# A change to a kernel

A Trainium2 kernel in raw Bass. Each change is traced through the code before it is run; then its result is given, and at the end why.

## The inputs

From the reference program:

~~~python
kernel_name = 'mk_xattn_seq_d1_seqx_r8_237627'
_drawn_inputs = setup_inputs
def setup_inputs(seed: int=0):
    np.random.seed(seed)
    _w = jnp.asarray
    def _rec_inputs():
        import jax
        import jax.numpy as jnp
        _rk = jax.random.key(seed)
        x = -0.0002928 + 1 * jax.random.normal(jax.random.fold_in(_rk, 1), (64, 64, 256), jnp.float32)
        _lenS = 64 - jax.random.randint(jax.random.fold_in(_rk, 7), (64,), 0, max(1, 64 // 4) + 1, jnp.int32)
        _lenS2 = 64 - jax.random.randint(jax.random.fold_in(_rk, 8), (64,), 0, max(1, 64 // 4) + 1, jnp.int32)
        _ctx_2048P = jax.random.normal(jax.random.fold_in(_rk, 11), (64, 16, 256), jnp.float32)
        _ctx_2048c = jax.random.dirichlet(jax.random.fold_in(_rk, 511), 0.3 * jnp.ones((16,), jnp.float32), (64, 64))
        _ctx_2048t = jnp.einsum('bsk,bkd->bsd', _ctx_2048c, _ctx_2048P)
        _ctx_2048t = _ctx_2048t * jax.lax.rsqrt(jnp.mean(jnp.square(_ctx_2048t)) + 1e-12) * 0.953939
        ctx_2048 = -1.39393e-06 + 0.999914 * (_ctx_2048t + 0.3 * jax.random.normal(jax.random.fold_in(_rk, 611), (64, 64, 256), jnp.float32))
        return (x, ctx_2048)
    x, ctx_2048 = _rec_inputs()
    def _L0_xattn_setup():
        import jax, jax.numpy as jnp
        import numpy as np
        N, C, S, S2, H, CTX = (4, 64, 256, 256, 8, 64)
        EPS = 1e-05
        key = jax.random.key(seed)
        ks = jax.random.split(key, 6)
        sd = lambda fan: 1.0 / np.sqrt(fan)
        return {'input': jax.random.normal(ks[0], (N, C, S), jnp.float32), 'context': jax.random.normal(ks[1], (N, CTX, S2), jnp.float32), 'gamma': jnp.ones((C,), jnp.float32), 'beta': jnp.zeros((C,), jnp.float32), 'Wq': jax.random.normal(ks[2], (C * H, C), jnp.float32) * sd(C), 'bq': jnp.zeros((C * H,), jnp.float32), 'Wkv': jax.random.normal(ks[3], (C * H * 2, CTX), jnp.float32) * sd(CTX), 'bkv': jnp.zeros((C * H * 2,), jnp.float32), 'Wo': jax.random.normal(ks[4], (C, C * H), jnp.float32) * sd(C * H), 'bo': jnp.zeros((C,), jnp.float32)}
    _L0_xattn_all = _L0_xattn_setup()
    _L0_xattn_in = {k: v for k, v in _L0_xattn_all.items() if k in ('gamma', 'beta', 'Wq', 'bq', 'Wkv', 'bkv', 'Wo', 'bo')}
    del _L0_xattn_all
    return {'x': x, 'ctx_2048': ctx_2048, 'L0_xattn_gamma': _L0_xattn_in['gamma'], 'L0_xattn_beta': _L0_xattn_in['beta'], 'L0_xattn_Wq': _L0_xattn_in['Wq'], 'L0_xattn_bq': _L0_xattn_in['bq'], 'L0_xattn_Wkv': _L0_xattn_in['Wkv'], 'L0_xattn_bkv': _L0_xattn_in['bkv'], 'L0_xattn_Wo': _L0_xattn_in['Wo'], 'L0_xattn_bo': _L0_xattn_in['bo']}
def setup_inputs(seed=0):
    import zlib
    import numpy as np
    out = dict(_drawn_inputs(seed))
    spreads = {'L0_xattn_gamma': (1.0, 0.2),
     'L0_xattn_beta': (0.0, 0.1),
     'L0_xattn_bq': (0.0, 0.1),
     'L0_xattn_bkv': (0.0, 0.1),
     'L0_xattn_bo': (0.0, 0.1)}
    factors = {}
    for name, (base, spread) in spreads.items():
        noise = np.random.default_rng([zlib.crc32(name.encode()), seed]).standard_normal(out[name].shape)
        drawn = base * np.exp(spread * noise) if base else spread * noise
        out[name] = jnp.asarray(drawn.astype(out[name].dtype))
    for name, factor in factors.items():
        out[name] = (out[name] * factor).astype(out[name].dtype)
    return out
~~~

## The kernel

This version passes the check below. Lines that stand in the diff are not repeated here, as marked.

~~~python
from contextlib import ExitStack
import concourse.bass as bass
from concourse import mybir
F32 = mybir.dt.float32
F32R = mybir.dt.float32r
ALU = mybir.AluOpType
ACT = mybir.ActivationFunctionType
AX = mybir.AxisListType
B, C, S = 64, 64, 256
K, CK = 256, 64
H = 8
EPS = 1e-5
SCALE = float(C) ** -0.5
PS = 2
NPAIR = B // PS
UNITS = PS * H
# ... lines 17 to 55 stand in the diff
    def shift(self, n):
        return Pair(self.j, self.c + n)
    def exists(self):
        return not isinstance(self.j, int) or 0 <= self.c < NPAIR
    def first(self):
        return isinstance(self.j, int) and self.c == 0
    def parity(self):
        return self.c % 2
    def count(self, per_pair, k):
        return self.j * (2 * per_pair) + (per_pair * self.c + k)
    def dma_count(self, k):
        return self.j * 16 + 16 * (self.c // 2 + k)
    def rows(self):
        return self.j * (2 * PS) + PS * self.c
def of_step(pair, item):
    return (pair.shift(item // UNITS), item % UNITS)
def work(pair, order):
    for at, kind, item in in_order(order):
        owner = pair.shift(-int(at // UNITS))
        if owner.exists():
            yield kind, item, owner
def wait(eng, sem, value):
    if not isinstance(value, int) or value > 0:
        eng.wait_ge(sem, value)
def on_both_halves(vector):
    return vector.unsqueeze(0).broadcast_to([2, C])
def walk(eng, steps):
    steps(Pair(0, -1))
    steps(Pair(0, 0))
    with eng.Fori(0, (NPAIR - 2) // 2) as j:
        steps(Pair(j, 1))
        steps(Pair(j, 2))
    steps(Pair(0, NPAIR - 1))
    steps(Pair(0, NPAIR))
def build(nc, x, ctx, gamma, beta, Wq, bq, Wkv, bkv, Wo, bo, out):
    stack = ExitStack()
    with stack:
        def sb(name, shape, dt=F32):
            return stack.enter_context(nc.sbuf_tensor(name, shape, dt))
        def pb(name, shape):
            return stack.enter_context(nc.psum_tensor(name, shape, F32))
        def sem(name):
            return stack.enter_context(nc.semaphore(name))
        wq2 = sb("wq2", [128, HP, 2, C])
        wk = sb("wk", [128, HP, CK])
        wv2 = sb("wv2", [128, HP, 2, CK])
        wo = sb("wo", [C, H * C])
        bq_col = sb("bq_col", [128, HP])
        bv_col = sb("bv_col", [128, HP])
        bo2 = sb("bo2", [128, 1])
        gamma2 = sb("gamma2", [128, 1])
        beta_col = sb("beta_col", [C, 1])
# ... lines 108 to 121 stand in the diff
        minus_half = sb("minus_half", [128, PS])
        x2 = [sb(f"x2_{i}", [128, PS, S]) for i in range(2)]
        c2 = [sb(f"c2_{i}", [128, PS, K]) for i in range(2)]
        x_res = [sb(f"x_res_{i}", [128, S]) for i in range(2)]
        moments = sb("moments", [128, PS, 6])
        mean_var = sb("mean_var", [128, PS, 2])
        mean = sb("mean", [128, PS])
        centred = sb("centred", [128, PS])
        squared = sb("squared", [128, PS])
        spread = sb("spread", [128, PS])
# ... lines 132 to 151 stand in the diff
        qk_loaded = sem("qk_loaded")
        weights_loaded = sem("weights_loaded")
        x_loaded = [sem(f"x_loaded_{i}") for i in range(2)]
        c_loaded = [sem(f"c_loaded_{i}") for i in range(2)]
        x_res_loaded = [sem(f"x_res_loaded_{i}") for i in range(2)]
        y_free = [sem(f"y_free_{i}") for i in range(2)]
        consts_ready = sem("consts_ready")
        w_mm = sem("w_mm")
        w_act = sem("w_act")
        w_dve = sem("w_dve")
        moments_ready = sem("moments_ready")
        mean_var_ready = sem("mean_var_ready")
        mean_summed = sem("mean_summed")
        centred_ready = sem("centred_ready")
        squared_ready = sem("squared_ready")
        spread_ready = sem("spread_ready")
        var_summed = sem("var_summed")
# ... lines 169 to 182 stand in the diff
        recip_ready = sem("recip_ready")
        probs_ready = sem("probs_ready")
        probs_turned = sem("probs_turned")
        probs_t_act = sem("probs_t_act")
        probs_t_dve = sem("probs_t_dve")
        values_summed = sem("values_summed")
        values_ready = sem("values_ready")
        attended = sem("attended")
        y_ready = sem("y_ready")
        ACT_EVACS = [u for u in range(UNITS) if u not in DVE_EVACS]
        def probs_t_wait(eng, pair, unit):
            if unit in DVE_EVACS:
                order = sorted(DVE_EVACS)
                wait(eng, probs_t_dve, pair.count(len(order), order.index(unit) + 1))
            else:
                wait(eng, probs_t_act, pair.count(len(ACT_EVACS), ACT_EVACS.index(unit) + 1))
        qk_weights = [(gamma2[:, :], on_both_halves(gamma))] + [
            (wq2[:, :, i, :], Wq.rearrange("(p r) c -> r p c", r=128)) for i in range(2)]
        out_weights = [(wo[:, :], Wo), (bv_col[:, :], bkv[H * C:2 * H * C].rearrange("(p r) -> r p", r=128)),
                       (bo2[:, :], on_both_halves(bo))]
        k_weights = [(wk[:, :, :], Wkv[0:H * C, :].rearrange("(p r) c -> r p c", r=128))]
        v_weights = [(beta_col[:, :], beta.unsqueeze(1)), (bq_col[:, :], bq.rearrange("(p r) -> r p", r=128))] + [
            (wv2[:, :, i, :], Wkv[H * C:2 * H * C, :].rearrange("(p r) c -> r p c", r=128)) for i in range(2)]
        QK_DMAS = len(qk_weights) + len(k_weights)
        OTHER_DMAS = len(out_weights) + len(v_weights)
        def load_weights(eng, weights, loaded):
            for dst, src in weights:
                eng.dma_start(dst, src, allow_slow_non_contiguous=True).then_inc(loaded, 16)
        block = stack.enter_context(nc.Block())
        @block.sync
        def _(sync):
            def load_x(pair, row):
                p = pair.parity()
                src = x[bass.ds(row, PS), :, :].rearrange("s c q -> c s q")
                for half in range(2):
                    sync.dma_start(x2[p][64 * half:64 * half + 64, :, :], src).then_inc(x_loaded[p], 16)
            def load_c(pair, row):
                p = pair.parity()
                src = ctx[bass.ds(row, PS), :, :].rearrange("s c q -> c s q")
                for half in range(2):
                    sync.dma_start(c2[p][64 * half:64 * half + 64, :, :], src).then_inc(c_loaded[p], 16)
            load_x(Pair(0, 0), 0)
            for p in range(2):
                sync.sem_inc(y_free[p], 16)
            load_weights(sync, k_weights, qk_loaded)
            load_c(Pair(0, 0), 0)
            load_weights(sync, v_weights, weights_loaded)
            load_x(Pair(0, 1), 2)
            load_c(Pair(0, 1), 2)
# ... lines 232 to 266 stand in the diff
                steps(Pair(j, 1))
                steps(Pair(j, 2))
            for c in range(NPAIR - 3, NPAIR + 1):
                steps(Pair(0, c))
            for p in range(2):
                sync.wait_ge(y_free[p], 16 * (NPAIR // 2 + 1))
        @block.tensor
        def _(pe):
            def query_key_products():
# ... lines 276 to 282 stand in the diff
                for p in range(HP):
                    mm = pe.transpose(turned[0][:, C * p:C * p + C], wo[:, 128 * p:128 * p + 128], ident[0:64, 0:64])
                mm.then_inc(w_mm, 1)
                pe.wait_ge(w_act, 3)
                for p in range(HP):
                    pe.matmul(turned[1][:, p:p + 1], qk[0:64, 2 * p:2 * p + 2, :], beta_col[:, :], start=True, stop=True)
                for p in range(HP):
                    for r in (0, 64):
# ... lines 291 to 300 stand in the diff
                                   wv2[r:r + 64, h // 2, :, :], wo_t2[r:r + 64, h // 2, 0, :], start=True, stop=True)
                mm.then_inc(w_mm, 1)
                for p in range(HP):
# ... lines 304 to 345 stand in the diff
                if owner.exists():
                    probs_t_wait(pe, owner, v)
                for kt in range(KT):
                    for qt in range(QT):
# ... lines 350 to 383 stand in the diff
                wait(pe, spread_ready, pair.count(1, 1))
                pe.matmul(misc[:, PS:2 * PS], ones[:, :], spread[:, :], start=True, stop=True
# ... lines 386 to 404 stand in the diff
                        sum_spreads(owner)
            pe.wait_ge(consts_ready, 4)
            walk(pe, steps)
        @block.scalar
        def _(act):
            def query_key_steps():
                act.wait_ge(qk_loaded, 16 * QK_DMAS)
# ... lines 412 to 426 stand in the diff
                    act.copy(u_t[:, i::2, :], turned[i][:, 0:HP * C].rearrange("r (p c) -> r p c", p=HP)
                             ).then_inc(w_act, 1)
            def copy_turned(pair, unit):
# ... lines 430 to 466 stand in the diff
                        copy_turned(owner, item)
                    else:
                        copy_values(owner, item)
            load_weights(act, qk_weights, qk_loaded)
            load_weights(act, out_weights, weights_loaded)
            walk(act, steps)
        @block.vector
        def _(dve):
            def query_key_steps():
# ... lines 476 to 523 stand in the diff
                for s in range(PS):
                    dve.bn_stats(moments[:, s, :], x2[p][:, s, :]).then_inc(moments_ready, 1)
            def channel_mean_var(pair):
                for s in range(PS):
                    dve.bn_aggr(mean_var[:, s, :], moments[:, s, :]).then_inc(mean_var_ready, 1)
            def channel_spread(pair):
                wait(dve, mean_summed, pair.count(1, 1))
                dve.tensor_copy(mean[:, :], misc[:, 0:PS]).then_inc(centred_ready, 1)
                dve.tensor_tensor(centred[:, :], mean_var[:, :, 0], misc[:, 0:PS], ALU.subtract
                                  ).then_inc(centred_ready, 1)
                wait(dve, centred_ready, pair.count(2, 2))
                dve.tensor_tensor(squared[:, :], centred[:, :], centred[:, :], ALU.mult).then_inc(squared_ready, 1)
                wait(dve, squared_ready, pair.count(1, 1))
                dve.tensor_tensor(spread[:, :], squared[:, :], mean_var[:, :, 1], ALU.add).then_inc(spread_ready, 1)
            def sample_variance(pair):
                wait(dve, var_summed, pair.count(1, 1))
                dve.tensor_scalar(variance[:, :], misc[:, PS:2 * PS], EPS, None, ALU.add).then_inc(variance_ready, 1)
# ... lines 541 to 573 stand in the diff
                        row_max(owner, item)
                    elif kind == "recip":
                        reciprocal(owner, item)
                    elif kind == "moments":
                        channel_moments(owner)
                        wait(dve, moments_ready, owner.count(2, 2))
                    elif kind == "mean_var":
                        channel_mean_var(owner)
                    elif kind == "spread":
                        channel_spread(owner)
                    elif kind == "sample_var":
# ... lines 585 to 592 stand in the diff
        @block.gpsimd
        def _(pool):
            pool.memset(ident[:, :], 0.0).then_inc(consts_ready, 1)
            pool.memset(ones[:, :], 1.0 / 128).then_inc(consts_ready, 1)
            pool.memset(minus_half[:, :], -0.5).then_inc(consts_ready, 1)
            pool.wait_ge(consts_ready, 3)
            pool.affine_select(out=ident[:, :], in_=ident[:, :], compare_op=ALU.not_equal, fill=1.0, base=0,
                               pattern=[[-1, 128]], channel_multiplier=1).then_inc(consts_ready, 1)
            def divide(pair, unit):
                wait(pool, recip_ready, pair.count(UNITS, unit + 1))
                p = probs[:, unit % PROBS, :, :]
                pool.tensor_tensor(p, p, recip[:, unit, :].unsqueeze(2).broadcast_to([128, QT, K]), ALU.mult
                                   ).then_inc(probs_ready, 1)
# ... lines 606 to 641 stand in the diff
    import numpy as np
    import concourse.bacc as bacc
    from concourse.bass_utils import run_bass_kernel_spmd
    nc = bacc.Bacc("TRN2", target_bir_lowering=False, num_devices=1)
    arrays, args = {}, []
    for name in _INS:
        a = np.ascontiguousarray(inputs[name])
        arrays[f"in_{name}"] = a
        args.append(nc.dram_tensor(f"in_{name}", a.shape, mybir.dt.from_np(a.dtype), kind="ExternalInput").ap())
    args.append(nc.dram_tensor("out", (B, C, S), F32, kind="ExternalOutput").ap())
    build(nc, *args)
    r = run_bass_kernel_spmd(nc, [arrays], core_ids=[0])
    return r.results[0]["out"]
~~~

## The check

Each version is built for the chip and then run in the instruction-level simulator with its race detector on. The run must end, and the outputs must be finite and agree with the reference within bounds. A version can fail by a data race, a semaphore race, a deadlock, NaN or inf, wrong values, a read of memory that it has not written, or a refusal by the build. The simulator fills memory that was never written with NaN and refuses most reads of bytes that still belong to an earlier tile.

## Change 1, to the kernel above

~~~diff
--- before.py
+++ after.py
@@ -17,39 +17,41 @@
 QT = S // 128
 KT = K // 128
 HP = H // 2
-FILL_BANKS = 4
+FILL_PAIRS = 2
 PT_BANKS = 2
 PROBS = 8
 PROBS_T = 8
 DVE_EVACS = frozenset(range(0, UNITS, 2))
 def every(kind, at, count, distance=1.0):
     return [(at + distance * i, kind, i) for i in range(count)]
-PROJ, VALUES, DISTANCE = -8.57, -4.16, 1.87
-PE_ORDER = (every("scores", -3.69, UNITS) + every("proj", PROJ, HP, 4) + every("turn", 1.26, UNITS)
-            + every("attend", 4.1, H, PS) + every("values", VALUES, PS * KT, DISTANCE)
+STEPS = UNITS // 2
+SCORES, PROJ, VALUES = -3.7, -8.5, -5.6
+PE_ORDER = (every("scores", SCORES, STEPS, 2) + [(PROJ, "proj", 0), (PROJ + 4.9, "proj", 1)] + every("turn", 1.26, UNITS)
+            + every("attend", 6.1, HP, 4) + every("values", VALUES, KT, 4)
             + [(-13.42, "mean", 0), (-11.99, "var", 0)])
-ACT_ORDER = (every("t_hi", PROJ + 0.21, HP, 4) + every("exp", -2.39, UNITS)
+ACT_ORDER = ([(PROJ + 0.4, "t_even", 0), (PROJ + 5.4, "t_even", 1)] + every("exp", -2.39, UNITS)
              + [work for work in every("copy", 1.27, UNITS) if work[2] not in DVE_EVACS]
-             + every("values", VALUES + 0.38, PS * KT, DISTANCE))
-DVE_ORDER = (every("t_lo", PROJ + 1.08, HP, 4) + every("max", -3.24, UNITS) + every("recip", -1.98, UNITS)
+             + [(VALUES + 1.1, "values", 0), (VALUES + 5.0, "values", 1)])
+DVE_ORDER = ([(PROJ + 0.6, "t_odd", 0), (PROJ + 5.6, "t_odd", 1)] + every("max", -3.24, UNITS) + every("recip", -1.98, UNITS)
              + [work for work in every("copy", 0.93, UNITS) if work[2] in DVE_EVACS]
              + [(-15.75, "moments", 0), (-14.01, "mean_var", 0), (-13.2, "spread", 0),
-                (-12.47, "sample_var", 0), (-11.46, "norm", 0), (-7.73, "c_hi", 0), (18.63, "result", 0)])
-POOL_ORDER = every("divide", -1.67, UNITS) + [(-12.79, "root", 0), (-11.54, "x_lo", 0), (-7.21, "c_lo", 0)]
-SYNC_ORDER = (every("t_hi", PROJ + 0.21 + 0.5, HP, 4) + every("t_lo", PROJ + 1.08 + 1.0, HP, 4)
-              + [(-11.46 + 1.0, "load_x", 0), (-7.21 + 2.0, "load_c", 0), (8.5, "residual", 0),
-                 (18.63 + 1.0, "store", 0)])
+                (-12.47, "sample_var", 0), (-11.46, "norm", 0), (20.63, "result", 0)])
+POOL_ORDER = every("divide", -1.67, UNITS) + [(-12.79, "root", 0)]
+SYNC_ORDER = [(-11.46 + 1.0, "load_x", 0), (SCORES + 2 * STEPS - 0.5, "load_c", 0), (10.5, "residual", 0),
+              (20.63 + 1.0, "store", 0)]
 def in_order(order):
     return sorted(order, key=lambda work: work[0] % UNITS)
 _kinds = [_kind for _, _kind, _ in in_order(DVE_ORDER)]
 assert _kinds[(_kinds.index("moments") + 1) % len(_kinds)] != "mean_var"
-FILLS = [(_kind, _item, _at) for _at, _kind, _item in in_order(PE_ORDER) if _kind in ("scores", "proj")]
+FILLS = [(_kind, _item, _at) for _at, _kind, _item in in_order(PE_ORDER) if _kind in ("scores", "proj", "values")]
 NFILL = len(FILLS)
-assert NFILL % FILL_BANKS == 0
+assert NFILL % FILL_PAIRS == 0
 def fill_of(kind, item):
     return [f[:2] for f in FILLS].index((kind, item))
-def bank_of(kind, item):
-    return fill_of(kind, item) % FILL_BANKS
+def banks_of(kind, item):
+    return fill_of(kind, item) % FILL_PAIRS
+def unit_of(head, sample):
+    return 4 * (head // 2) + 2 * sample + head % 2
 class Pair:
     def __init__(self, j, c):
         self.j, self.c = j, c
@@ -108,14 +110,10 @@
         gamma_scaled = sb("gamma_scaled", [128, 1])
         qk = sb("qk", [128, H, CK])
         qk_gamma = sb("qk_gamma", [128, H, CK])
-        w_straight = sb("w_straight", [128, H, CK], F32R)
-        w_crossed = sb("w_crossed", [128, H, CK], F32R)
         d_part = sb("d_part", [128, HP])
         d_col = sb("d_col", [128, HP])
         wo_t2 = sb("wo_t2", [128, HP, 2, C])
         u_t = sb("u_t", [128, H, C])
-        u_straight = sb("u_straight", [128, H, C], F32R)
-        u_crossed = sb("u_crossed", [128, H, C], F32R)
         out_bias = sb("out_bias", [128, 1])
         ident = sb("ident", [128, 128])
         ones = sb("ones", [128, 128])
@@ -132,20 +130,15 @@
         variance = sb("variance", [128, PS])
         rstd = sb("rstd", [128, PS])
         xhat = [sb(f"xhat_{i}", [128, PS, S]) for i in range(2)]
-        x_stack = [sb(f"x_stack_{i}", [128, PS, S], F32R) for i in range(2)]
-        c_straight = [sb(f"c_straight_{i}", [128, PS, K], F32R) for i in range(2)]
-        c_crossed = [sb(f"c_crossed_{i}", [128, PS, K], F32R) for i in range(2)]
         values = [sb(f"values_{i}", [128, PS, KT, H, C]) for i in range(2)]
-        t_up = sb("t_up", [128, HP, PS, S], F32R)
-        t_low = sb("t_low", [128, HP, PS, S], F32R)
-        t_stack = sb("t_stack", [128, H, PS, S], F32R)
+        t = sb("t", [128, HP, PS, S])
         neg_max = sb("neg_max", [128, UNITS, QT])
         denom = sb("denom", [128, UNITS, QT])
         recip = sb("recip", [128, UNITS, QT])
         probs = sb("probs", [128, PROBS, QT, K])
         probs_t = sb("probs_t", [128, PROBS_T, KT, S])
         y = [sb(f"y_{i}", [128, S]) for i in range(2)]
-        fill = [pb(f"fill_{i}", [128, 512]) for i in range(FILL_BANKS)]
+        fill = [pb(f"fill_{i}", [128, 2, 512]) for i in range(FILL_PAIRS)]
         turned = [pb(f"turned_{i}", [128, 512]) for i in range(PT_BANKS)]
         out_bank = pb("out_bank", [128, 512])
         misc = pb("misc", [128, 512])
@@ -169,14 +162,9 @@
         variance_ready = sem("variance_ready")
         rstd_ready = sem("rstd_ready")
         xhat_ready = sem("xhat_ready")
-        x_hi_ready = sem("x_hi_ready")
-        x_stack_ready = sem("x_stack_ready")
-        c_hi_ready = sem("c_hi_ready")
-        c_lo_ready = sem("c_lo_ready")
         projected = sem("projected")
-        t_hi_ready = sem("t_hi_ready")
-        t_lo_ready = sem("t_lo_ready")
-        t_stacked = [sem(f"t_stacked_{i}") for i in range(HP)]
+        t_even_ready = sem("t_even_ready")
+        t_odd_ready = sem("t_odd_ready")
         scored = sem("scored")
         max_ready = sem("max_ready")
         exp_ready = sem("exp_ready")
@@ -232,35 +220,24 @@
             def steps(pair):
                 rows = {}
                 for kind, item, owner in work(pair, SYNC_ORDER):
-                    if kind not in ("t_hi", "t_lo"):
-                        row = (owner.shift(2) if kind.startswith("load") else owner).rows()
-                        rows[kind] = row if isinstance(row, int) else sync.snap(row)
+                    row = (owner.shift(2) if kind.startswith("load") else owner).rows()
+                    rows[kind] = row if isinstance(row, int) else sync.snap(row)
                 for kind, item, owner in work(pair, SYNC_ORDER):
                     p = owner.parity()
                     if kind == "load_x" and owner.shift(2).exists():
                         wait(sync, xhat_ready, owner.count(2, 2))
                         load_x(owner.shift(2), rows[kind])
                     elif kind == "load_c" and owner.shift(2).exists():
-                        wait(sync, c_lo_ready, owner.count(2, 2))
+                        wait(sync, scored, owner.count(STEPS, STEPS))
                         load_c(owner.shift(2), rows[kind])
                     elif kind == "residual":
-                        wait(sync, attended, owner.count(H, 1 - H))
+                        wait(sync, attended, owner.count(HP, 1 - HP))
                         sync.dma_start(x_res[p][:, :], x[bass.ds(rows[kind], PS), :, :].rearrange("s c q -> (s c) q")
                                        ).then_inc(x_res_loaded[p], 16)
                     elif kind == "store":
                         wait(sync, y_ready, owner.count(1, 1))
                         sync.dma_start(out[bass.ds(rows[kind], PS), :, :].rearrange("s c q -> (s c) q"),
                                        y[p][:, :]).then_inc(y_free[p], 16)
-                    elif kind == "t_hi":
-                        wait(sync, t_hi_ready, owner.count(HP, item + 1))
-                        for o in range(2):
-                            sync.dma_start(t_stack[0:64, 2 * item + o, :, :].bitcast(F32),
-                                           t_up[64 * o:64 * o + 64, item, :, :].bitcast(F32)).then_inc(t_stacked[item], 16)
-                    elif kind == "t_lo":
-                        wait(sync, t_lo_ready, owner.count(HP, item + 1))
-                        for o in range(2):
-                            sync.dma_start(t_stack[64:128, 2 * item + o, :, :].bitcast(F32),
-                                           t_low[64 * o:64 * o + 64, item, :, :].bitcast(F32)).then_inc(t_stacked[item], 16)
             for c in (-1, 0):
                 steps(Pair(0, c))
             with sync.Fori(0, (NPAIR - 4) // 2) as j:
@@ -276,7 +253,7 @@
                 pe.wait_ge(qk_loaded, 16 * QK_DMAS)
                 for h in range(H):
                     r = 64 * (h % 2)
-                    mm = pe.matmul(fill[h % 2][:, CK * (h // 2):CK * (h // 2) + CK],
+                    mm = pe.matmul(fill[0][:, h % 2, CK * (h // 2):CK * (h // 2) + CK],
                                    wq2[r:r + 64, h // 2, :, :], wk[r:r + 64, h // 2, :], start=True, stop=True)
                 mm.then_inc(w_mm, 1)
                 pe.wait_ge(weights_loaded, 16 * OTHER_DMAS)
@@ -291,10 +268,10 @@
                         mm = pe.matmul(turned[1][r:r + 64, HP + p:HP + p + 1], wk[r:r + 64, p, :],
                                        bq_col[r:r + 64, p:p + 1], start=True, stop=True)
                 mm.then_inc(w_mm, 1)
-                pe.wait_ge(w_dve, 4)
+                pe.wait_ge(w_dve, 1)
             def output_value_products():
-                pe.wait_ge(w_act, 6)
-                pe.wait_ge(w_dve, 6)
+                pe.wait_ge(w_act, 5)
+                pe.wait_ge(w_dve, 3)
                 for h in range(H):
                     r = 64 * (h % 2)
                     mm = pe.matmul(turned[h % 2][:, C * (h // 2):C * (h // 2) + C],
@@ -304,42 +281,59 @@
                     mm = pe.matmul(out_bank[:, 0:1], wo_t2[:, p, :, :], bv_col[:, p:p + 1],
                                    start=(p == 0), stop=(p == HP - 1))
                 mm.then_inc(w_mm, 1)
-            def free_bank(pair, k):
-                k -= FILL_BANKS
-                if k < 0:
-                    pair, k = pair.shift(-1), k + NFILL
-                kind, item, step = FILLS[k]
-                owner = pair.shift(-int(step // UNITS))
-                if owner.exists():
-                    if kind == "scores":
-                        wait(pe, exp_ready, owner.count(UNITS, item + 1))
-                    else:
-                        wait(pe, t_lo_ready, owner.count(HP, item + 1))
-            def scores(pair, v, bank):
-                h, s, p = v // PS, v % PS, pair.parity()
+            def free_banks(pair, k):
+                for back in range(FILL_PAIRS, NFILL + 1, FILL_PAIRS):
+                    kind, item, step = FILLS[(k - back) % NFILL]
+                    owner = pair.shift(-(back > k) - int(step // UNITS))
+                    if owner.exists():
+                        if kind == "scores":
+                            wait(pe, exp_ready, owner.count(UNITS, 2 * item + 2))
+                        elif kind == "proj":
+                            wait(pe, t_even_ready, owner.count(HP // 2, item + 1))
+                            wait(pe, t_odd_ready, owner.count(HP // 2, item + 1))
+                        else:
+                            wait(pe, values_ready, owner.count(KT, item + 1))
+                        break
+            def scores(pair, step, banks):
+                hp, s, p = step // PS, step % PS, pair.parity()
                 for qt in range(QT):
-                    lhs = t_stack[:, h, s, 128 * qt:128 * qt + 128]
-                    dst = bank[:, K * qt:K * qt + K]
-                    pe.matmul(dst, lhs, c_straight[p][:, s, :], start=True, stop=False)
-                    mm = pe.matmul(dst, lhs, c_crossed[p][:, s, :], start=False, stop=True)
+                    for o in range(2):
+                        r = 64 * o
+                        mm = pe.matmul(banks[:, o, K * qt:K * qt + K], t[r:r + 64, hp, s, 128 * qt:128 * qt + 128],
+                                       c2[p][r:r + 64, s, :], start=True, stop=True)
                 mm.then_inc(scored, 1)
-            def project(pair, hp, bank):
-                xs = x_stack[pair.parity()][:, :, :]
-                pe.matmul(bank[:, :], w_straight[:, 2 * hp:2 * hp + 2, :], xs, start=True, stop=False)
-                pe.matmul(bank[:, :], w_crossed[:, 2 * hp:2 * hp + 2, :], xs, start=False, stop=True).then_inc(projected, 1)
-            def fill_bank(pair, kind, item, owner):
+            def project(pair, i, banks):
+                for o in range(2):
+                    r = 64 * o
+                    hp = 2 * i + o
+                    mm = pe.matmul(banks[:, o, :], qk_gamma[r:r + 64, 2 * hp:2 * hp + 2, :],
+                                   xhat[pair.parity()][r:r + 64, :, :], start=True, stop=True)
+                mm.then_inc(projected, 1)
+            def make_values(pair, kt, banks):
+                for s in range(PS):
+                    r = 64 * s
+                    mm = pe.matmul(banks[:, s, :], c2[pair.parity()][r:r + 64, s, 128 * kt:128 * kt + 128],
+                                   u_t[r:r + 64, :, :], start=True, stop=True)
+                mm.then_inc(values_summed, 1)
+            def fill_banks(pair, kind, item, owner):
                 k = fill_of(kind, item)
-                free_bank(pair, k)
+                free_banks(pair, k)
+                banks = fill[k % FILL_PAIRS]
                 if kind == "scores":
+                    if item % (2 * PS) == 0:
+                        wait(pe, t_even_ready, owner.count(HP // 2, item // (2 * PS) + 1))
+                        wait(pe, t_odd_ready, owner.count(HP // 2, item // (2 * PS) + 1))
+                    scores(owner, item, banks)
+                elif kind == "proj":
                     if item == 0:
-                        wait(pe, c_lo_ready, owner.count(2, 2))
-                    if item % (2 * PS) == 0:
-                        wait(pe, t_stacked[item // (2 * PS)], owner.count(64, 64))
-                    scores(owner, item, fill[k % FILL_BANKS])
+                        wait(pe, xhat_ready, owner.count(2, 2))
+                    project(owner, item, banks)
                 else:
                     if item == 0:
-                        wait(pe, x_stack_ready, owner.count(1, 1))
-                    project(owner, item, fill[k % FILL_BANKS])
+                        wait(pe, c_loaded[owner.parity()], owner.dma_count(1) * 2)
+                        if owner.first():
+                            pe.wait_ge(w_act, 7)
+                    make_values(owner, item, banks)
             def turn_probs(pair, unit):
                 wait(pe, probs_ready, pair.count(UNITS, unit + 1))
                 owner, v = of_step(pair, unit - PT_BANKS)
@@ -350,34 +344,22 @@
                         mm = pe.transpose(turned[unit % PT_BANKS][:, S * kt + 128 * qt:S * kt + 128 * qt + 128],
                                           probs[:, unit % PROBS, qt, 128 * kt:128 * kt + 128], ident[:, :])
                 mm.then_inc(probs_turned, 1)
-            def attend(pair, h):
-                units = [PS * h + s for s in range(PS)]
-                for unit in units:
+            def attend(pair, hp):
+                for unit in (4 * hp + 2, 4 * hp + 3):
                     probs_t_wait(pe, pair, unit)
-                if h == 0:
-                    wait(pe, values_ready, pair.count(PS * KT, PS * KT))
+                if hp == 0:
+                    wait(pe, values_ready, pair.count(KT, KT))
                     wait(pe, y_ready, pair.count(1, 0))
-                for kt in range(KT):
-                    for s in range(PS):
-                        mm = pe.matmul(out_bank[64 * s:64 * s + 64, 0:S], values[pair.parity()][:, s, kt, h, :],
-                                       probs_t[:, units[s] % PROBS_T, kt, :],
-                                       start=(h == 0 and kt == 0), stop=(h == H - 1 and kt == KT - 1))
+                for h in (2 * hp, 2 * hp + 1):
+                    for kt in range(KT):
+                        for s in range(PS):
+                            mm = pe.matmul(out_bank[64 * s:64 * s + 64, 0:S], values[pair.parity()][:, s, kt, h, :],
+                                           probs_t[:, unit_of(h, s) % PROBS_T, kt, :],
+                                           start=(h == 0 and kt == 0), stop=(h == H - 1 and kt == KT - 1))
                 mm.then_inc(attended, 1)
-            def make_values(pair, i):
-                s, kt = i // KT, i % KT
-                if i == 0:
-                    wait(pe, c_lo_ready, pair.count(2, 2))
-                    wait(pe, variance_ready, pair.count(1, 1))
-                    if pair.first():
-                        pe.wait_ge(w_dve, W_DVE)
-                else:
-                    wait(pe, values_ready, pair.count(PS * KT, i))
-                lhs = c_straight[pair.parity()][:, s, 128 * kt:128 * kt + 128]
-                pe.matmul(misc[:, :], lhs, u_straight[:, :, :], start=True, stop=False)
-                pe.matmul(misc[:, :], lhs, u_crossed[:, :, :], start=False, stop=True).then_inc(values_summed, 1)
             def sum_means(pair):
                 wait(pe, mean_var_ready, pair.count(2, 2))
-                wait(pe, values_ready, pair.count(PS * KT, 0))
+                wait(pe, variance_ready, pair.count(1, 0))
                 pe.matmul(misc[:, 0:PS], ones[:, :], mean_var[:, :, 0], start=True, stop=True
                           ).then_inc(mean_summed, 1)
             def sum_spreads(pair):
@@ -386,19 +368,17 @@
                           ).then_inc(var_summed, 1)
             def steps(pair):
                 for kind, item, owner in work(pair, PE_ORDER):
-                    if kind == "proj" and owner.first():
-                        if item == 0:
+                    if owner.first() and item == 0:
+                        if kind == "proj":
                             query_key_products()
-                        elif item == 1:
+                        elif kind == "values":
                             output_value_products()
-                    if kind in ("scores", "proj"):
-                        fill_bank(pair, kind, item, owner)
+                    if kind in ("scores", "proj", "values"):
+                        fill_banks(pair, kind, item, owner)
                     elif kind == "turn":
                         turn_probs(owner, item)
                     elif kind == "attend":
                         attend(owner, item)
-                    elif kind == "values":
-                        make_values(owner, item)
                     elif kind == "mean":
                         sum_means(owner)
                     else:
@@ -412,15 +392,13 @@
                 act.mul(gamma_scaled[:, :], gamma2[:, :], SCALE).then_inc(w_act, 1)
                 act.wait_ge(w_mm, 1)
                 for i in range(2):
-                    act.copy(qk[:, i::2, :], fill[i][:, 0:HP * CK].rearrange("r (p c) -> r p c", p=HP)
+                    act.copy(qk[:, i::2, :], fill[0][:, i, 0:HP * CK].rearrange("r (p c) -> r p c", p=HP)
                              ).then_inc(w_act, 1)
-                act.wait_ge(w_dve, 1)
-                act.copy(w_crossed[:, :, :], qk_gamma[:, :, :]).then_inc(w_act, 1)
                 act.wait_ge(w_mm, 2)
                 for i in range(2):
                     act.copy(wo_t2[:, :, i, :], turned[0][:, 0:HP * C].rearrange("r (p c) -> r p c", p=HP)
                              ).then_inc(w_act, 1)
-                act.wait_ge(w_dve, 6)
+                act.wait_ge(w_dve, 3)
             def output_value_steps():
                 act.wait_ge(w_mm, 4)
                 for i in range(2):
@@ -430,37 +408,38 @@
                 wait(act, probs_turned, pair.count(UNITS, unit + 1))
                 owner, older = of_step(pair, unit - PROBS_T)
                 if owner.exists():
-                    wait(act, attended, owner.count(H, older // PS + 1))
+                    wait(act, attended, owner.count(HP, older // (2 * PS) + 1))
                 act.copy(probs_t[:, unit % PROBS_T, :, :], turned[unit % PT_BANKS][:, :]
                          ).then_inc(probs_t_act, 1)
             def exponentials(pair, unit):
-                bank = fill[bank_of("scores", unit)]
+                bank = fill[banks_of("scores", unit // 2)][:, unit % 2, :]
                 wait(act, max_ready, pair.count(UNITS, unit + 1))
                 wait(act, probs_turned, pair.count(UNITS, unit + 1 - PROBS))
                 for qt in range(QT):
                     ins = act.activation(probs[:, unit % PROBS, qt, :], bank[:, K * qt:K * qt + K], ACT.Exp,
                                          bias=neg_max[:, unit, qt:qt + 1], accum_out=denom[:, unit, qt:qt + 1])
                 ins.then_inc(exp_ready, 1)
-            def t_hi(pair, hp):
-                wait(act, projected, pair.count(HP, hp + 1))
+            def t_even(pair, i):
+                wait(act, projected, pair.count(HP // 2, i + 1))
                 if pair.shift(-1).exists():
-                    wait(act, scored, pair.shift(-1).count(UNITS, 2 * PS * (hp + 1)))
-                act.activation(t_up[:, hp, :, :], fill[bank_of("proj", hp)][:, :], ACT.Identity,
-                               bias=d_col[:, hp:hp + 1]).then_inc(t_hi_ready, 1)
-            def copy_values(pair, i):
-                wait(act, values_summed, pair.count(PS * KT, i + 1))
-                if i == 0:
-                    wait(act, attended, pair.count(H, -H))
-                act.copy(values[pair.parity()][:, i // KT, i % KT, :, :], misc[:, :]).then_inc(values_ready, 1)
+                    wait(act, scored, pair.shift(-1).count(STEPS, 2 * PS * (i + 1)))
+                act.activation(t[:, 2 * i, :, :], fill[banks_of("proj", i)][:, 0, :], ACT.Identity,
+                               bias=d_col[:, 2 * i:2 * i + 1]).then_inc(t_even_ready, 1)
+            def copy_values(pair, kt):
+                wait(act, values_summed, pair.count(KT, kt + 1))
+                if kt == 0:
+                    wait(act, attended, pair.count(HP, -HP))
+                act.copy(values[pair.parity()][:, :, kt, :, :], fill[banks_of("values", kt)][:, :, :]
+                         ).then_inc(values_ready, 1)
             def steps(pair):
                 for kind, item, owner in work(pair, ACT_ORDER):
-                    if kind == "t_hi" and owner.first():
-                        if item == 0:
+                    if owner.first() and item == 0:
+                        if kind == "t_even":
                             query_key_steps()
-                        elif item == 1:
+                        elif kind == "values":
                             output_value_steps()
-                    if kind == "t_hi":
-                        t_hi(owner, item)
+                    if kind == "t_even":
+                        t_even(owner, item)
                     elif kind == "exp":
                         exponentials(owner, item)
                     elif kind == "copy":
@@ -476,48 +455,36 @@
                 dve.wait_ge(w_act, 3)
                 dve.tensor_scalar(qk_gamma[:, :, :], qk[:, :, :], gamma_scaled[:, 0:1], None, ALU.mult
                                   ).then_inc(w_dve, 1)
-                dve.wait_ge(w_dve, 1)
-                dve.tensor_copy(w_straight[:, :, :], qk_gamma[:, :, :]).then_inc(w_dve, 1)
-                dve.wait_ge(w_dve, 2)
-                dve.wait_ge(w_act, 4)
-                for w, r in ((w_straight, 64), (w_crossed, 0)):
-                    dve.tensor_tensor(w[r:r + 64, :, :], qk_gamma[r:r + 64, :, :], w[r:r + 64, :, :].bitcast(F32),
-                                      ALU.subtract).then_inc(w_dve, 1)
                 dve.wait_ge(w_mm, 3)
                 dve.tensor_scalar(d_part[:, :], turned[1][:, 0:HP], SCALE, None, ALU.mult).then_inc(w_dve, 1)
-                dve.wait_ge(w_dve, 5)
+                dve.wait_ge(w_dve, 2)
                 dve.scalar_tensor_tensor(out=d_col[:, :], in0=turned[1][:, HP:2 * HP], scalar=SCALE, in1=d_part[:, :],
                                          op0=ALU.mult, op1=ALU.add).then_inc(w_dve, 1)
+                dve.wait_ge(w_dve, 3)
             def output_value_steps():
-                dve.wait_ge(w_act, 8)
-                dve.tensor_copy(u_straight[:, :, :], u_t[:, :, :]).then_inc(w_dve, 1)
-                dve.tensor_copy(u_crossed[:, :, :], u_t[:, :, :]).then_inc(w_dve, 1)
-                dve.wait_ge(w_dve, 8)
-                for u, r in ((u_straight, 64), (u_crossed, 0)):
-                    dve.tensor_tensor(u[r:r + 64, :, :], u_t[r:r + 64, :, :], u[r:r + 64, :, :].bitcast(F32),
-                                      ALU.subtract).then_inc(w_dve, 1)
                 dve.wait_ge(w_mm, 5)
                 dve.tensor_tensor(out_bias[:, :], out_bank[:, 0:1], bo2[:, :], ALU.add).then_inc(w_dve, 1)
             def copy_turned(pair, unit):
                 wait(dve, probs_turned, pair.count(UNITS, unit + 1))
                 owner, older = of_step(pair, unit - PROBS_T)
                 if owner.exists():
-                    wait(dve, attended, owner.count(H, older // PS + 1))
+                    wait(dve, attended, owner.count(HP, older // (2 * PS) + 1))
                 dve.tensor_copy(probs_t[:, unit % PROBS_T, :, :], turned[unit % PT_BANKS][:, :]
                                 ).then_inc(probs_t_dve, 1)
             def row_max(pair, unit):
-                wait(dve, scored, pair.count(UNITS, unit + 1))
+                wait(dve, scored, pair.count(STEPS, unit // 2 + 1))
                 dve.tensor_reduce(neg_max[:, unit, :],
-                                  fill[bank_of("scores", unit)][:, :].rearrange("p (t k) -> p t k", t=QT),
+                                  fill[banks_of("scores", unit // 2)][:, unit % 2, :].rearrange("p (t k) -> p t k", t=QT),
                                   AX.X, ALU.max, negate=True).then_inc(max_ready, 1)
             def reciprocal(pair, unit):
                 wait(dve, exp_ready, pair.count(UNITS, unit + 1))
                 dve.reciprocal(recip[:, unit, :], denom[:, unit, :]).then_inc(recip_ready, 1)
-            def t_lo(pair, hp):
-                wait(dve, t_hi_ready, pair.count(HP, hp + 1))
-                dve.scalar_tensor_tensor(out=t_low[:, hp, :, :], in0=fill[bank_of("proj", hp)][:, :], scalar=d_col[:, hp:hp + 1],
-                                         in1=t_up[:, hp, :, :].bitcast(F32), op0=ALU.add, op1=ALU.subtract
-                                         ).then_inc(t_lo_ready, 1)
+            def t_odd(pair, i):
+                wait(dve, projected, pair.count(HP // 2, i + 1))
+                if pair.shift(-1).exists():
+                    wait(dve, scored, pair.shift(-1).count(STEPS, 2 * PS * (i + 1)))
+                dve.tensor_scalar(t[:, 2 * i + 1, :, :], fill[banks_of("proj", i)][:, 1, :], d_col[:, 2 * i + 1:2 * i + 2],
+                                  None, ALU.add).then_inc(t_odd_ready, 1)
             def channel_moments(pair):
                 p = pair.parity()
                 wait(dve, x_loaded[p], pair.dma_count(1) * 2)
@@ -541,33 +508,28 @@
             def normalise(pair):
                 wait(dve, rstd_ready, pair.count(1, 1))
                 if not isinstance(pair.j, int) or pair.c > 1:
-                    wait(dve, projected, pair.count(HP, -HP))
+                    wait(dve, projected, pair.count(HP // 2, -(HP // 2)))
                 for s in range(PS):
                     dve.tensor_scalar(xhat[pair.parity()][:, s, :], x2[pair.parity()][:, s, :], mean[:, s:s + 1], rstd[:, s:s + 1],
                                       ALU.subtract, ALU.mult).then_inc(xhat_ready, 1)
-                wait(dve, xhat_ready, pair.count(2, 2))
-                dve.tensor_copy(x_stack[pair.parity()][:, :, :], xhat[pair.parity()][:, :, :]).then_inc(x_hi_ready, 1)
-            def context_hi(pair):
-                p = pair.parity()
-                wait(dve, c_loaded[p], pair.dma_count(1) * 2)
-                dve.tensor_copy(c_straight[p][0:64, :, :], c2[p][0:64, :, :]).then_inc(c_hi_ready, 1)
-                dve.tensor_copy(c_crossed[p][64:128, :, :], c2[p][64:128, :, :]).then_inc(c_hi_ready, 1)
             def result(pair):
                 p = pair.parity()
-                wait(dve, attended, pair.count(H, H))
+                wait(dve, attended, pair.count(HP, HP))
+                if pair.first():
+                    dve.wait_ge(w_dve, 4)
                 wait(dve, x_res_loaded[p], pair.dma_count(1))
                 wait(dve, y_free[p], pair.dma_count(1))
                 dve.scalar_tensor_tensor(out=y[p][:, :], in0=out_bank[:, 0:S], scalar=out_bias[:, 0:1], in1=x_res[p][:, :],
                                          op0=ALU.add, op1=ALU.add).then_inc(y_ready, 1)
             def steps(pair):
                 for kind, item, owner in work(pair, DVE_ORDER):
-                    if kind == "t_lo" and owner.first():
+                    if kind == "t_odd" and owner.first():
                         if item == 0:
                             query_key_steps()
                         elif item == 1:
                             output_value_steps()
-                    if kind == "t_lo":
-                        t_lo(owner, item)
+                    if kind == "t_odd":
+                        t_odd(owner, item)
                     elif kind == "copy":
                         copy_turned(owner, item)
                     elif kind == "max":
@@ -585,8 +547,6 @@
                         sample_variance(owner)
                     elif kind == "norm":
                         normalise(owner)
-                    elif kind == "c_hi":
-                        context_hi(owner)
                     else:
                         result(owner)
             walk(dve, steps)
@@ -606,36 +566,13 @@
             def inverse_root(pair):
                 wait(pool, variance_ready, pair.count(1, 1))
                 pool.tensor_tensor(rstd[:, :], variance[:, :], minus_half[:, :], ALU.pow).then_inc(rstd_ready, 1)
-            def x_lo(pair):
-                wait(pool, x_hi_ready, pair.count(1, 1))
-                half = x_stack[pair.parity()][64:128, :, :]
-                pool.tensor_tensor(half, xhat[pair.parity()][64:128, :, :], half.bitcast(F32), ALU.subtract).then_inc(x_stack_ready, 1)
-            def context_lo(pair):
-                p = pair.parity()
-                wait(pool, c_hi_ready, pair.count(2, 2))
-                pool.tensor_tensor(c_straight[p][64:128, :, :], c2[p][64:128, :, :],
-                                   c_crossed[p][64:128, :, :].bitcast(F32), ALU.subtract).then_inc(c_lo_ready, 1)
-                wait(pool, c_lo_ready, pair.count(2, 1))
-                pool.tensor_tensor(c_crossed[p][0:64, :, :], c2[p][0:64, :, :],
-                                   c_straight[p][0:64, :, :].bitcast(F32), ALU.subtract).then_inc(c_lo_ready, 1)
             def steps(pair):
-                done = None
                 for kind, item, owner in work(pair, POOL_ORDER):
-                    if kind in ("x_lo", "c_lo") and done:
-                        wait(pool, probs_ready, done[0].count(UNITS, done[1] + 1))
                     if kind == "divide":
                         divide(owner, item)
-                        done = owner, item
-                    elif kind == "root":
+                    else:
                         inverse_root(owner)
-                    elif kind == "x_lo":
-                        x_lo(owner)
-                        wait(pool, x_stack_ready, owner.count(1, 1))
-                    else:
-                        context_lo(owner)
-                        wait(pool, c_lo_ready, owner.count(2, 2))
             walk(pool, steps)
-W_DVE = 11
 _INS = ["x", "ctx_2048", "L0_xattn_gamma", "L0_xattn_beta", "L0_xattn_Wq", "L0_xattn_bq", "L0_xattn_Wkv",
         "L0_xattn_bkv", "L0_xattn_Wo", "L0_xattn_bo"]
 def kernel(**inputs):
~~~

### Trace

1. Hunks in order.
   - Constants: `fill` becomes two tensors of [128, 2, 512]. "scores" has 8 steps, "proj" 2, "values" 2 and "attend" 4. "values" joins FILLS.
   - Buffers: the F32R operands and stacks go; `t` [128, HP, PS, S] in fp32 arrives.
   - Semaphores: `t_even_ready` and `t_odd_ready` replace the hi, lo and stacked ones.
   - Sync: `load_c` waits `scored`, `residual` counts HP, and the t DMAs go.
   - PE: new `free_banks`, `scores`, `project`, `make_values`, `attend`; new setup thresholds.
   - ACT: `t_even`, a two-bank `copy_values`, setup counts.
   - DVE: `t_odd`, a shorter setup, a `w_dve` wait in `result`.
   - Pool: the low-part subtractions go.

2. Space and legality. PSUM: each `fill` tensor is 4096 bytes per partition, so 2×2 + 2 + 1 + 1 = 8 banks. SBUF shrinks. Each matmul writes one bank: `banks[:, o, :]` is 512 fp32. The ACT copy reads two adjacent banks, 1024 elements; the Trainium skill allows one instruction to read several banks. Its destination holds 2×8×64 = 1024 elements. The old copy already paired [8, 64] with 512. Operands are fp32 on both sides.

3. Are row tiles ever put into one bank of `fill`? In `scores` and `project`, r = 64·o goes to bank o; in `make_values`, r = 64·s goes to bank s; in setup, r = 64·(h%2) goes to `fill[0][:, h % 2, ...]`. Each bank of `fill` sees one row tile per fill. The PSUM page of the Trainium skill forbids two row tiles in one bank at once, and this layout keeps them apart.

4. Algebra. `qk` holds c on both partition halves because `wq2` is doubled, and `xhat` does because x is loaded twice, so either half gives the projection. i=1, o=1 gives hp=3, stored at `t[:, 3]` with `d_col[:, 3:4]`. Scores step 5 has hp=2, s=1, and its banks o=0,1 are units 10 and 11. `unit_of(4,1)` = 8+2 = 10 and `unit_of(5,1)` = 11. `u_t` is doubled through `wv2`. `values[:, :, kt]` takes s from the bank index. Values agree.

5. Fill order modulo 16: s2 .3, s3 2.3, s4 4.3, s5 6.3, p0 7.5, s6 8.3, s7 10.3, v0 10.4, s0 12.3, p1 12.4, s1 14.3, v1 14.4. That is twelve, and 12 % 2 = 0. Pair 0 holds s2 s4 p0 s7 s0 s1; pair 1 holds s3 s5 s6 v0 p1 v1. `free_banks` for s0 in a middle step waits s7: exp_ready 16. For p1 it waits v0: values_ready 1 of the next pair. For s2 it looks back across the step to s1, owner pair−1+1, exp_ready 4. In step −1, s0 finds s7 absent and goes on to p0 of pair 0. In step NPAIR−1, s7 finds p0 absent and falls back to s4, exp_ready 10. No overwrite is left open.

6. Can these waits form a cycle? s0 (PE 12.3) needs exp15 (ACT 12.61). ACT first runs values0 at 11.5 (v0 issued at 10.4) and copy11 at 12.27 (turn11 issued at 12.26). DVE reaches max15 at 11.76 after copy10 at 10.93, whose turn10 was at 11.26. All precede s0 on PE. s1 (14.3) needs exp1 (14.61), behind copy13 at 14.27, and turn13 is at 14.26. s2 (.3) needs exp3 (.61), behind copy15 at .27, and turn15 is at .26. s6 (8.3) needs exp11 (8.61), behind copy7 at 8.27; turn7 is at 8.26. s4 needs exp5 at 2.61, behind copy1 (turn1 at 2.26). p0 needs exp9 at 6.61, behind copy5 (turn5 at 6.26). The margins are thin but each dependency is issued earlier.

7. Statistics: DVE spread 2.8 waits PE mean 2.58; DVE variance 3.53 waits PE var 4.01. PE's turn2 at 3.26 needs divide2 (.33) and copy0 (.93), both earlier than the DVE wait. Norm at 4.54 precedes p0 at 7.5. Result at 4.63 needs attend3 at 2.1, and attend0 at 6.1 needs result. No cycle.

8. Setup counts. `w_act`: gamma 1, qk 2–3, wo_t2 4–5, u_t 6–7. `w_dve`: qk_gamma 1, d_part 2, d_col 3, out_bias 4. PE waits 3, 1, then 5 and 3, then 7. ACT waits `w_dve` 3 before using `d_col`. `w_mm` 4 and 5 come from the first v0 at 10.4, ahead of ACT values0 at 11.5 and DVE t_odd1 at 13.1. No threshold exceeds its supply.

9. Does attend0 overwrite `out_bank` before `out_bias` is read? The old explicit wait on `W_DVE` is gone. DVE issues out_bias before t_odd1 and before copies 0 and 2. Attend0 waits probs_t_dve for unit 2. The Trainium skill calls the VectorE queue strict FIFO and starts the next operation only after the pipe drains, so the later increment follows the read. `result` waits `w_dve` 4 itself for the scalar.

10. `t` is single. `t_even(i)` and `t_odd(i)` wait scored 4(i+1) of the previous pair, exactly the steps reading hp 2i and 2i+1. `xhat` is double; norm waits projected 2c−2, all of pair c−2.

11. `c2`: PE now reads it directly. v0 waits c_loaded 32·(c//2+1): 32 for pair 0, 64 for pair 2. s0 follows v0. The reload waits scored 8c+8, after v1 and all scores; PE completes in order. The reload for c+2 at sync 11.8 of step c precedes v0 of c+2 in step c+1. Sync's store (5.63) and residual (10.5) rest on earlier work.

12. `probs_t`: copy8 waits attended 1, copy12 waits 2, next copy4 waits 4. Attend waits units 4hp+2 on DVE and 4hp+3 on ACT, counts that include units 4hp and 4hp+1. `misc`: sum_means waits the previous variance_ready, which follows the DVE reads. Residual waits attended 4c−3, implying y_ready of pair c−2.

13. ACT `t_even` reads bank 0 while DVE `t_odd` reads bank 1. Exp of unit u waits max of u, and max of u+1 uses the other bank. No bank is shared in time.

14. Forecast: no fault was found. The riskiest access is attend0's first write of `out_bank` against the out_bias read, closed by `probs_t_wait(pe, pair, unit)` on a later DVE copy. The tight fill order comes next, and step 6 closes it.

Verdict before the run: it passes the check (chance of passing: 85 in 100).

### Result

The version passed the check. It also gave the right result on a Trainium2 chip.

## Why change 1 passed

A near version deadlocked:

~~~text
DeadlockException: Deadlock detected!
simulate(): machine quiescent with 30 timeline(s) still parked — deadlock:
  core 0 I-1276: parked on SemWait { wait: SyncWait { sync_type: semaphore, id: 132, ant_name: Some("probs_turned"), wait_mode: sem_ge_imm, wait_value: Some(8), wait_reg: None }, receive_overhead_ns: 8 }
  core 0 I-1840: parked on SemWait { wait: SyncWait { sync_type: semaphore, id: 127, ant_name: Some("scored"), wait_mode: sem_ge_imm, wait_value: Some(7), wait_reg: None }, receive_overhead_ns: 7 }
[cut]
~~~

From that version to this one:

~~~diff
--- before.py
+++ after.py
@@ -26,5 +26,5 @@
     return [(at + distance * i, kind, i) for i in range(count)]
 STEPS = UNITS // 2
-SCORES, PROJ, VALUES = -4.4, -9.2, -6.3
+SCORES, PROJ, VALUES = -3.7, -8.5, -5.6
 PE_ORDER = (every("scores", SCORES, STEPS, 2) + [(PROJ, "proj", 0), (PROJ + 4.9, "proj", 1)] + every("turn", 1.26, UNITS)
             + every("attend", 6.1, HP, 4) + every("values", VALUES, KT, 4)
@@ -346,5 +346,5 @@
                 mm.then_inc(probs_turned, 1)
             def attend(pair, hp):
-                for unit in range(4 * hp, 4 * hp + 4):
+                for unit in (4 * hp + 2, 4 * hp + 3):
                     probs_t_wait(pe, pair, unit)
                 if hp == 0:
~~~

The version holds because each refill of a `fill` pair comes late enough in the PE order. The tightest places include step 6 of the scores. `free_banks` makes it wait for step 5, so for `exp_ready` 12, which is unit 11. ACT has exp 11 at 8.61, behind copy 7 at 8.27, and copy 7 waits for `probs_turned` 8 from turn 7, at PE 8.26. With `SCORES` = -3.7, step 6 stands at 8.3, 0.04 after turn 7.

The near version had `SCORES` = -4.4, so step 6 stood at 7.6, ahead of turn 7. PE then waited for exp 11, ACT waited in copy 7, and turn 7 stood behind step 6 on PE: a cycle already in the first pair. The message fits. The wait for `probs_turned` 8 is copy 7, and the wait for `scored` 7 is likely DVE's row max of unit 12, which needs step 6. The fills just before step 6 clear: step 5 at 5.6 needs exp 7, behind turn 3 at 4.26, and the projection at 6.8 needs exp 9, behind turn 5 at 6.26.

The rule comes from the code: each engine issues its list in order, and `free_banks` waits on another engine's list. The shorter wait list in `attend` does not break the cycle, since the turn 7 it involves stands behind step 6. That edit alone was not run.

The trace in hindsight. The forecast was right, and step 6 decided it: it names "copy7 at 8.27; turn7 is at 8.26" against step 6 of the scores at 8.3, the place where the near version stopped. Its other margins recount correctly. Step 14 ranks the first write of `out_bank` as riskiest and this order only next; the near run shows the order was the tight one. Step 9 says the VectorE queue "starts the next operation only after the pipe drains"; the skill page adds that a next operation that is not held starts earlier. The ordering there rests on in-order completion and the later copy's increment. The pass settles the doubts about `out_bank`, the setup counts and the shared tensors in the simulator; the chip's right result was a separate run.

To carry over. When PE order offsets move or a fill starts to use a bank pair, write out for each fill the exponential it waits for, the ACT copy queued before that, and the PE turn that copy needs. The turn must stand before the fill in the PE list.
